# A change to a kernel

A Trainium2 kernel in raw Bass. Each change is traced through the code before it is run; then its result is given, and at the end why.

## The inputs

From the reference program:

~~~python
kernel_name = 'mk_decoder_preln_d4_seqx_r4_610c40'
~~~

The reference program's inputs, by name, type and shape:

~~~text
x: float32 [8, 256, 256]
ctx_1024: float32 [8, 256, 256]
mask_Bx1xSxS2_ik0: int32 [8, 1, 256, 256]
mask_Bx1xS2_ik0: int32 [8, 1, 256]
mask_BxS2_bk1: bool [8, 256]
L0_attn_in_proj_w: float32 [4864, 256]
L0_attn_in_proj_b: float32 [4864]
L0_attn_conv_w: float32 [2304, 4]
L0_attn_dt_bias: float32 [32]
L0_attn_A_log: float32 [32]
L0_attn_L: float32 [32, 15]
L0_attn_D: float32 [32]
L0_attn_norm_w: float32 [2048]
L0_attn_out_proj_w: float32 [256, 2048]
L0_attn_out_proj_b: float32 [256]
L0_xattn_Wq: float32 [256, 256]
L0_xattn_bq: float32 [256]
L0_xattn_Wk: float32 [256, 256]
L0_xattn_bk: float32 [256]
L0_xattn_Wv: float32 [256, 256]
L0_xattn_bv: float32 [256]
L0_xattn_Wo: float32 [256, 256]
L0_xattn_bo: float32 [256]
L0_ffn_gate_w: float32 [8, 256]
L0_ffn_gate_b: float32 [8]
L0_ffn_w1: float32 [8, 256, 256]
L0_ffn_b1: float32 [8, 256]
L0_ffn_w3: float32 [8, 256, 256]
L0_ffn_b3: float32 [8, 256]
L0_ffn_w2: float32 [8, 256, 256]
L0_ffn_b2: float32 [8, 256]
L0_ffn_ws1: float32 [512, 256]
L0_ffn_bs1: float32 [512]
L0_ffn_ws3: float32 [512, 256]
L0_ffn_bs3: float32 [512]
L0_ffn_ws2: float32 [256, 512]
L0_ffn_bs2: float32 [256]
L1_attn_Wq: float32 [256, 256]
L1_attn_Wk: float32 [256, 256]
L1_attn_Wv: float32 [256, 256]
L1_attn_Wo: float32 [256, 256]
L1_attn_bo: float32 [256]
L1_attn_w: float32 [16]
L1_attn_v: float32 [16]
L1_xattn_Wv: float32 [256, 256]
L1_xattn_Wk: float32 [256, 256]
L1_xattn_Wq: float32 [256, 256]
L1_xattn_Wo: float32 [256, 256]
L1_xattn_bo: float32 [256]
L1_ffn_w_gate: float32 [768, 256]
L1_ffn_w_up: float32 [768, 256]
L1_ffn_w_down: float32 [256, 768]
L2_attn_A: float32 [64]
L2_attn_B: float32 [64, 256]
L2_attn_C: float32 [256, 64]
L2_attn_D: float32 [256]
L2_attn_log_dt: float32 [256]
L2_ffn_switch_w: float32 [256, 8]
L2_ffn_switch_b: float32 [8]
L2_ffn_w1: float32 [8, 256, 1024]
L2_ffn_b1: float32 [8, 1024]
L2_ffn_w2: float32 [8, 1024, 256]
L2_ffn_b2: float32 [8, 256]
L3_attn_Wq: float32 [256, 256]
L3_attn_bq: float32 [256]
L3_attn_Wk: float32 [256, 256]
L3_attn_bk: float32 [256]
L3_attn_Wv: float32 [256, 256]
L3_attn_bv: float32 [256]
L3_attn_gamma: float32 [256]
L3_attn_beta: float32 [256]
L3_xattn_Wq: float32 [256, 512]
L3_xattn_Wkv: float32 [256, 1024]
L3_xattn_Wo: float32 [512, 256]
L3_xattn_ln_x_g: float32 [256]
L3_xattn_ln_x_b: float32 [256]
L3_xattn_ln_l_g: float32 [256]
L3_xattn_ln_l_b: float32 [256]
L3_xattn_ln_o_g: float32 [256]
L3_xattn_ln_o_b: float32 [256]
L3_ffn_gate_w: float32 [8, 256]
L3_ffn_we_gate: float32 [8, 256, 256]
L3_ffn_we_up: float32 [8, 256, 256]
L3_ffn_we_down: float32 [8, 256, 256]
L3_ffn_ws_gate: float32 [512, 256]
L3_ffn_ws_up: float32 [512, 256]
L3_ffn_ws_down: float32 [256, 512]
~~~

## The kernel

This version passes the check below. Parts that the changes do not touch are left out, as marked.

~~~python
from contextlib import ExitStack
import numpy as np
import concourse.bass as bass
from concourse import mybir
P = 128
B, T, D = 8, 256, 256
N = B * T
NT = N // P
KD = D // P
TB = T // P
BLK = 512
NBLK = N // BLK
F32 = mybir.dt.float32
I32 = mybir.dt.int32
BF16 = mybir.dt.bfloat16
F32R = mybir.dt.float32r
U8 = mybir.dt.uint8
ACT = mybir.ActivationFunctionType
ALU = mybir.AluOpType
AX = mybir.AxisListType
ROWS = 4
# ... lines 22 to 24 left out
        self.nc, self.tag, self.ctx, self.by_name = nc, tag, ExitStack(), {}
# ... lines 26 to 29 left out
    def clear(self):
        for s in self.by_name.values():
            self.nc.sync.sem_clear(s)
        self.nc.all_engine_barrier()
    def close(self):
        self.ctx.close()
class Ring:
    def __init__(self, sig, name, bufs):
        self.filled, self.emptied, self.bufs = sig(name + "_filled"), sig(name + "_emptied"), bufs
        self.n_in = self.n_out = 0
    def claim(self, eng):
        if self.n_in >= len(self.bufs):
            eng.wait_ge(self.emptied, self.n_in - len(self.bufs) + 1)
        self.n_in += 1
        return self.bufs[(self.n_in - 1) % len(self.bufs)]
    def fill(self, ins):
        ins.then_inc(self.filled, 1)
    def take(self, eng):
        self.n_out += 1
        eng.wait_ge(self.filled, self.n_out)
        return self.bufs[(self.n_out - 1) % len(self.bufs)]
    def empty(self, ins):
        ins.then_inc(self.emptied, 1)
class Chain:
    def __init__(self, eng, sem):
        self.eng, self.sem, self.n = eng, sem, 0
    def link(self, ins):
        self.n += 1
        ins.then_inc(self.sem, 1)
        self.eng.wait_ge(self.sem, self.n)
class Core:
    def __init__(self, nc, ctx, dram):
        self.nc, self.dram = nc, dram
        sb = lambda name, shape, dt=F32: ctx.enter_context(nc.sbuf_tensor(name, shape, dt))
        self.x = sb("x_res", [P, NT, D])
        self.ctx = sb("ctx_tok", [P, NT, D])
        self.ctxT = sb("ctx_feat", [P, KD, N])
        self.xT = sb("x_feat", [P, KD, N])
        self.ident = sb("ident", [P, P])
        self.banks = [ctx.enter_context(nc.psum_tensor(f"bank{i}", [P, BLK], F32)) for i in range(8)]
    def tiles(self, stack, tag):
        return lambda name, shape, dt=F32: stack.enter_context(self.nc.sbuf_tensor(f"{tag}_{name}", shape, dt))
    def load(self, tag, pairs):
        nc, sig = self.nc, Signals(self.nc, tag)
        with nc.Block() as block:
            @block.sync
            def _(sp):
                for dst, src in pairs[0::2]:
                    sp.dma_start(dst, src).then_inc(sig("loaded_sp"), 16)
                sp.wait_ge(sig("loaded_sp"), 16 * len(pairs[0::2]))
            @block.scalar
            def _(act):
                for dst, src in pairs[1::2]:
                    act.dma_start(dst, src).then_inc(sig("loaded_act"), 16)
                if len(pairs) > 1:
                    act.wait_ge(sig("loaded_act"), 16 * len(pairs[1::2]))
# ... lines 86 to 89 left out
    sig = Signals(nc, tag)
    with nc.Block() as block:
        ring = Ring(sig, "turned", c.banks)
        @block.tensor
        def _(pe):
            for n in range(NBLK):
                for k in range(KD):
                    bank = ring.claim(pe)
                    for j in range(4):
                        last = nc.tensor.transpose(bank[:, j * P:(j + 1) * P], src[:, 4 * n + j, k * P:(k + 1) * P], c.ident[:])
                    ring.fill(last)
        @block.scalar
        def _(act):
            for n in range(NBLK):
                for k in range(KD):
                    bank = ring.take(act)
                    ring.empty(nc.scalar.activation(dstT[:, k, n * BLK:(n + 1) * BLK], bank[:], ACT.Copy))
    sig.clear()
    sig.close()
def normalise(c, tag, src, dst=None, dstT=None, gain=None, shift=None, eps=1e-5, loads=()):
    nc = c.nc
    sig = Signals(nc, tag)
    with ExitStack() as stack:
        sb = c.tiles(stack, tag)
        stats = sb("stats", [P, NT, 6])
        mv = sb("mv", [P, NT, 2])
        rstd = sb("rstd", [P, NT, 3])
# ... lines 117 to 120 left out
            def _(sp):
                for to, come_from in loads:
                    sp.dma_start(to, come_from).then_inc(sig("loaded"), 16)
                if loads:
                    sp.wait_ge(sig("loaded"), 16 * len(loads))
# ... lines 126 to 135 left out
                nc.vector.tensor_scalar_add(rstd[:, :, 0], mv[:, :, 1], eps).then_inc(sig("var_eps"), 1)
# ... lines 137 to 172 left out
def mixture(c, tag, n_routed, n_shared, M, gated, top, biases, renorm=False, capacity=None, parts=1, per_turn=2):
    nc = c.nc
    E = n_routed * parts + n_shared
    R = n_routed
    w = c.dram
    F = M * P
    act_fn = ACT.Silu if gated else ACT.Gelu_apprx_tanh
    with ExitStack() as stack:
        sb = c.tiles(stack, tag)
# ... lines 182 to 188 left out
        wh = [sb(f"wh{i}", [P, n_kinds, KD * F], F32R) for i in range(2)]
# ... lines 190 to 258 left out
                def _(sp):
                    fetch(sp, 0, 0, sig("raw0"))
                    fetch(sp, 1, 1, sig("raw1"))
                    sp.wait_ge(sig("raw1"), 16 * n_kinds)
                @block.gpsimd
                def _(pool):
                    pool.wait_ge(sig("raw0"), 16 * n_kinds)
                    split(pool, 0, sig("wh0"), sig("split0"))
                    for n in range(NBLK):
                        pool.wait_ge(sig("xh"), n + 1)
                        cols = slice(n * BLK, (n + 1) * BLK)
                        nc.gpsimd.tensor_tensor(xl[:, :, cols], c.xT[:, :, cols], xh[:, :, cols].bitcast(F32), ALU.subtract)
# ... lines 271 to 338 left out
                def _(pe):
                    for t in range(NT):
                        ring.fill(nc.tensor.matmul(ring.claim(pe)[:, 0:D], combT[:, t, :], down_b[:], start=True, stop=True))
                @block.vector
                def _(dve):
                    for t in range(NT):
                        bank = ring.take(dve)
                        ring.empty(nc.vector.tensor_tensor(c.x[:, t, :], bank[:, 0:D], c.x[:, t, :], ALU.add))
            sig.clear()
            sig.close()
        sig = Signals(nc, tag + "_ex")
        steps = [(i, n) for i in range(per_turn) for n in range(NBLK)]
        passes = ((0, 0), (0, 1), (1, 0))
        def turn(group, more):
            n_split = per_turn if more else per_turn - 1
            with nc.Block() as block:
# ... lines 355 to 426 left out
                def _(dve):
# ... lines 428 to 432 left out
                    def high(s):
                        i, n = steps[s]
                        for m in range(M):
                            q = s * M + m
                            if gated:
                                dve.wait_ge(up_ring.emptied, q + 1)
# ... lines 439 to 444 left out
                                dve.wait_ge(lin_ring.emptied, q + 1)
                            else:
                                dve.wait_ge(up_ring.emptied, q + 1)
                            if s >= 2 and m == 0:
                                dve.wait_ge(out_ring.filled, 2 * (s - 1))
                            nc.vector.tensor_copy(hh[s % 2][:, m, :], h[q % 2][:]).then_inc(sig("hh"), 1)
                    def add_out(s):
                        i, n = steps[s]
                        for half in range(2):
                            bank = out_ring.take(dve)
                            if s and half == 0:
                                dve.wait_ge(out_ring.emptied, 2 * s)
# ... lines 457 to 459 left out
                                                                      scalar=comb_t[:, i, t:t + 1], in1=c.x[:, t, :],
                                                                      op0=ALU.mult, op1=ALU.add)
                            out_ring.empty(last)
                    for s in range(len(steps)):
                        high(s)
                        if s:
                            add_out(s - 1)
                    add_out(len(steps) - 1)
            sig.clear()
        with nc.Fori(0, E // per_turn - 1) as group:
            turn(group, more=True)
        turn(E // per_turn - 1, more=False)
        sig.close()
def layer0_ffn(c):
    mixture(c, "L0f", 8, 2, 2, gated=True, top=2, biases=True)
def layer2_ffn(c):
# ... lines 476 to 835 stand in the diff
    causal = kind == "decay"
    twins = 2 if rows == 16 else 1
    DS = DV * twins
    HT = P // DS
    KC = C // P
    if causal:
        items = [(h, [(0, 0, P), (1, P, 2 * P)]) for h in range(H)]
    elif NK == T:
        items = [(h, [(0, 0, NK), (1, NK, NK)]) for h in range(H)]
    else:
        items = [(h, [(t, 0, NK)]) for h in range(H) for t in range(TB)]
    n, S = len(items), len(items[0][1])
    W = sum(nk for _, _, nk in items[0][1])
    LAG = 4 + twins
    BEHIND = LAG - 2 - causal
    with ExitStack() as stack:
        sb = c.tiles(stack, tag)
        xb = [sb(f"xb{i}", [P, KD, T]) for i in range(2)]
        cb = [sb(f"cb{i}", [P, KD, T]) for i in range(2)]
        qT = [sb(f"qT{i}", [P, MQ, T]) for i in range(2)]
        kT = [sb(f"kT{i}", [P, twins * MQ, NK]) for i in range(2)]
        v = [sb(f"v{i}", [P, KT, twins * C]) for i in range(2)]
        s_sb = [sb(f"s{i}", [P, W]) for i in range(4)]
        p_sb = [sb(f"p{i}", [P, W]) for i in range(LAG)]
        pT = [sb(f"pT{i}", [P, W]) for i in range(3)]
        nmax = [sb(f"nmax{i}", [P, n, S]) for i in range(2)]
        rsum = [sb(f"rsum{i}", [P, n, S]) for i in range(2)]
        bias = [sb(f"bias{i}", [P, TB if kind == "pairs" else 1, NK]) for i in range(2)]
        pairs = []
        wq, wk = sb("wq", [P, KD, MQ * P]), sb("wk", [P, KD, MQ * P])
        wv, wo = sb("wv", [P, KD, C]), sb("wo", [P, KC, D])
        cT = sb("cT", [P, KC, T])
        bo = sb("bo", [P, D])
# ... lines 869 to 875 left out
        if kind == "pairs":
            mask = [sb(f"mask{i}", [P, TB, NK], I32) for i in range(2)]
        if kind == "latent":
            mask = [sb(f"mask{i}", [P, 1, T], U8) for i in range(2)]
            og, ob = sb("og", [P, D]), sb("ob", [P, D])
            stats, mv, rstd = sb("stats", [P, TB, 6]), sb("mv", [P, TB, 2]), sb("rstd", [P, TB, 3])
            pairs += [(og[:], w[f"{tag}_og"].rearrange("(a n) -> a n", a=1).to_broadcast([P, D])),
                      (ob[:], w[f"{tag}_ob"].rearrange("(a n) -> a n", a=1).to_broadcast([P, D]))]
        if kind == "decay":
            rhat = sb("rhat", [P, H, 3 * P])
            dist = sb("dist", [P, 3 * P])
            future = sb("future", [P, P])
            wh, vh, ev = sb("wh", [P, H]), sb("vh", [P, H]), sb("ev", [P, H])
# ... lines 889 to 899 left out
                        nc.vector.tensor_scalar(rhat[:, h, P:], dist[:, P:], wh[:, h:h + 1], -1.0, ALU.mult, ALU.mult).then_inc(sig("minus_wr"), 1)
# ... lines 901 to 907 left out
                def _(act):
                    nc.scalar.activation(ev[:], vh[:], ACT.Exp).then_inc(sig("exped"), 1)
                    for h in range(H):
                        act.wait_ge(sig("minus_wr"), h + 1)
                        nc.scalar.activation(rhat[:, h, P:], rhat[:, h, P:], ACT.Exp, bias=vh[:, h:h + 1]).then_inc(sig("exped"), 1)
# ... lines 913 to 927 left out
                def _(pool):
                    for v_ in v:
                        nc.gpsimd.memset(v_[:], 0.0)
            sig.clear()
            sig.close()
        sig = Signals(nc, tag)
        with nc.Fori(0, B // ROWS) as turn:
            with nc.Block() as block:
# ... lines 936 to 947 left out
                def counts(project, attend, output):
                    before, at = 0, {}
                    for stage in stages:
                        at[stage] = before
                        before += {"project": project, "attend": attend, "output": output}[stage[0]]
                    return at
                t_at = counts(q_banks + v_banks, n, 0)
                s_at = counts(k_banks, n, 0)
                def source(i, r):
                    x_, c_ = xb[r % 2], cb[r % 2]
                    return (c_, i) if kind == "pairs" else (x_, i) if kind == "decay" else ((c_, i) if i < TB else (x_, i - TB))
                def parts(h):
                    p0 = h // twins * twins * rows
                    return p0 // P, h % twins * MQ + p0 // P, slice(p0 % P, p0 % P + twins * rows)
# ... lines 962 to 1098 left out
                def _(dve):
# ... lines 1100 to 1103 left out
                        vec.tensor_copy(cb[r % 2][:], src[:, :, bass.ts(row_of(r), T)]).then_inc(sig("sliced_c"), 1)
# ... lines 1105 to 1109 left out
                            vec.tensor_scalar(b_[:], b_[:], 1e20 * scale, None, ALU.mult).then_inc(sig("bias"), 1)
# ... lines 1111 to 1114 left out
                            vec.tensor_scalar(b_[:, :, 0:T], b_[:, :, 0:T], 3e38, None, ALU.mult).then_inc(sig("bias"), 1)
# ... lines 1116 to 1127 left out
                    def attend(r):
                        def scale_mask(i):
# ... lines 1130 to 1134 left out
                            if causal:
                                ins = vec.scalar_tensor_tensor(out=s[:], in0=bank[:, 0:W], scalar=0.0, in1=rhat[:, h, :],
                                                               op0=ALU.max, op1=ALU.mult)
                            else:
                                ins = vec.scalar_tensor_tensor(out=s[:], in0=bank[:, 0:W], scalar=scale,
# ... lines 1140 to 1160 left out
                        def reciprocal(i):
                            dve.wait_ge(sig("exp"), S * (r * n + i + 1))
                            rs = rsum[r % 2][:, i, :]
                            vec.reciprocal(rs, rs).then_inc(sig("reciprocal"), 1)
# ... lines 1165 to 1174 left out
                    def output(r):
                        xr = c.x[:, bass.ts(row_of(r), TB), :]
                        dve.wait_ge(sig("projected"), r + 1)
                        if r:
                            dve.wait_ge(sig("added"), r)
                        proj = out_bank[:].rearrange("p (t d) -> p t d", t=TB)
                        rowwise = lambda a: a[:].unsqueeze(1).to_broadcast([P, TB, D])
                        if kind == "latent":
# ... lines 1183 to 1188 left out
                            vec.tensor_scalar_add(rstd[:, :, 0], mv[:, :, 1], 1e-5).then_inc(sig("var_eps"), 1)
                            dve.wait_ge(sig("std"), r + 1)
                            ch.link(vec.reciprocal(rstd[:, :, 2], rstd[:, :, 1]))
                            for t in range(TB):
                                last = vec.tensor_scalar(y[:, t, :], proj[:, t, :], mv[:, t, 0:1], rstd[:, t, 2:3], ALU.subtract, ALU.mult)
                            last.then_inc(sig("out_read"), 1)
                            dve.wait_ge(sig("out_read"), r + 1)
                            ch.link(vec.tensor_tensor(y[:], y[:], rowwise(og), ALU.mult))
                            ch.link(vec.tensor_tensor(y[:], y[:], rowwise(ob), ALU.add))
                        else:
                            vec.tensor_tensor(y[:], proj, rowwise(bo), ALU.add).then_inc(sig("out_read"), 1)
                            dve.wait_ge(sig("out_read"), r + 1)
                        vec.tensor_tensor(xr, xr, y[:], ALU.add).then_inc(sig("added"), 1)
                    for stage, r in stages:
                        {"project": project, "attend": attend, "output": output}[stage](r)
            sig.clear()
        sig.close()
def layer1_attn(c):
    softmax_attention(c, "L1a", 16, 16, 2, 2, 16, "decay", 0.25)
# ... lines 1208 to 1215 stand in the diff
        c.ctxn = sb("ctxn", [P, KD, N])
        xn = sb("xn", [P, NT, D])
        affine = sb("affine", [P, 4, KD])
        c.load("L3xn_ld", [(affine[:], c.dram["L3x_ln"])])
        normalise(c, "n3x", c.x, dst=xn)
        normalise(c, "n3y", xn, dstT=c.xT, gain=affine[:, 0, :], shift=affine[:, 1, :])
        softmax_attention(c, "L3x", 8, 64, 4, 4, 64, "latent", 1.0 / 64.0,
                          norm=dict(src=c.ctx, dstT=c.ctxn, gain=affine[:, 2, :], shift=affine[:, 3, :]))
def layer1_ffn(c):
    nc, w = c.nc, c.dram
    I = 768
    MI = I // P
    QMAX = 32767.0
    with ExitStack() as stack:
        sb = c.tiles(stack, "L1f")
# ... lines 1231 to 1234 left out
        def scale_of(ch, vec, t, factor=None):
# ... lines 1236 to 1244 left out
        def quantise(ch, vec, a, t, low=True):
# ... lines 1246 to 1249 left out
        with ExitStack() as inner:
# ... lines 1251 to 1255 left out
            with nc.Block() as block:
                order = ("up", "gate", "down")
                ring = Ring(sig, "wt", c.banks[0:4])
# ... lines 1259 to 1280 left out
                def _(pool):
                    pool.wait_ge(sig("x_max"), 1)
                    nc.gpsimd.partition_all_reduce(s["x"][:, 0:1], s["x"][:, 0:1], P, bass.bass_isa.ReduceOp.max).then_inc(sig("x_all"), 1)
# ... lines 1284 to 1306 left out
        sig = Signals(nc, "L1f_u")
# ... lines 1308 to 1321 left out
                def _(act):
                    for m in range(MI):
                        bank = u_ring.take(act)
                        act.wait_ge(sig("u_max"), m + 1)
                        u_ring.empty(nc.scalar.activation(up[:, m, bass.ts(t, BLK)], bank[:], ACT.Copy, scale=s["x"][:, 1:2]))
# ... lines 1327 to 1409 left out
                def _(act):
                    for m in range(MI):
                        act.wait_ge(sig("gate_q"), m + 1)
                        if m >= 2:
                            act.wait_ge(sig("weighed"), m - 1)
                        nc.scalar.activation(sg[m % 2][:], gate[:, m, :], ACT.Sigmoid, scale=s["gate"][:, 1:2]).then_inc(sig("sigmoid"), 1)
            sig.clear()
            sig.close()
        sig = Signals(nc, "L1f_d")
# ... lines 1419 to 1443 left out
def layer2_attn(c):
    nc, w = c.nc, c.dram
    L, S = 64, 64
    START = (L - 1) // 2
    PAD = L - START - 1
    W = PAD + T + START + 1
    ON_TENSOR, ON_VECTOR, ON_GPSIMD = (list(range(*r)) for r in ((0, 20), (20, 49), (49, L)))
    with ExitStack() as stack:
        sb = c.tiles(stack, "L2a")
# ... lines 1453 to 1466 left out
                def _(pool):
                    nc.gpsimd.memset(u[:], 0.0).then_inc(sig("zeroed"), 1)
                @block.tensor
                def _(pe):
                    for k in range(KD):
                        last = nc.tensor.matmul(c.banks[0][:, 0:S], ones[:], cm[:, k, :], start=(k == 0), stop=(k == KD - 1))
                    last.then_inc(sig("c_sum"), 1)
# ... lines 1474 to 1498 left out
        acc = sb("acc", [P, KD, B, T])
# ... lines 1500 to 1502 left out
        sig = Signals(nc, "L2a")
# ... lines 1504 to 1527 left out
                        nc.gpsimd.tensor_tensor(acc_g[:, k], acc_g[:, k], product[n % 2][:], ALU.add).then_inc(sig("added"), 1)
# ... lines 1529 to 1574 left out
def layer3_attn(c):
    nc, w = c.nc, c.dram
    H, DH = 16, 16
    with ExitStack() as stack:
        sb = c.tiles(stack, "L3a")
        xn = sb("xn", [P, NT, D])
        wqk, wv = sb("wqk", [P, KD, 2 * D]), sb("wv", [P, KD, D])
# ... lines 1582 to 1595 left out
        sig = Signals(nc, "L3a")
# ... lines 1597 to 1723 left out
    H, DH, NA, LAG = 16, 16, 4, 2
    with ExitStack() as stack:
        sb = c.tiles(stack, "L0x")
        wq, wv, wk, wo = (sb(n, [P, KD, D]) for n in ("wq", "wv", "wk", "wo"))
        bq, bv, bk, bo = sb("bq", [P, KD]), sb("bv", [P, KD]), sb("bk", [P, D]), sb("bo", [P, D])
        causal = sb("causal", [P, 3 * P])
        ones, twin = sb("ones", [P, P]), sb("twin", [P, 2])
        xb, cb = ([sb(f"{n}{i}", [P, KD, T]) for i in range(2)] for n in ("xb", "cb"))
# ... lines 1732 to 1738 left out
        cT, y = sb("cT", [P, KD, T]), sb("y", [P, TB, D])
# ... lines 1740 to 1744 left out
        sig = Signals(nc, "L0x_z")
        with nc.Block() as block:
            @block.gpsimd
            def _(pool):
                for k2_ in k2:
                    nc.gpsimd.memset(k2_[:], 0.0)
        sig.close()
        sig = Signals(nc, "L0x")
# ... lines 1753 to 1903 left out
                        vec.tensor_tensor(y[:], out_bank[:].rearrange("p (t d) -> p t d", t=TB), wide(bo), ALU.add).then_inc(sig("out_read"), 1)
                        dve.wait_ge(sig("out_read"), r + 1)
                        xr = c.x[:, bass.ts(row_of(r), TB), :]
                        vec.tensor_tensor(xr, xr, y[:], ALU.add).then_inc(sig("added"), 1)
# ... lines 1908 to 1913 left out
    H, HD, DI, KC = 32, 64, 2048, 4
# ... lines 1915 to 1921 left out
        sb = c.tiles(stack, "L0a")
# ... lines 1923 to 1930 left out
        dh, bo = sb("dh", [P, H]), sb("bo", [P, D])
# ... lines 1932 to 1941 left out
        xb = sb("xb", [P, KD, T])
# ... lines 1943 to 1945 left out
        pre, sp, ex1 = sb("pre", [P, 2, MH, T]), sb("sp", [P, 2, MH, T]), sb("soft", [P, 2, MH, T])
# ... lines 1947 to 1951 left out
        wv = sb("wv", [P, DI])
# ... lines 1953 to 1961 left out
        sig = Signals(nc, "L0a_c")
        with nc.Block() as block:
            @block.scalar
            def _(act):
                nc.scalar.activation(nega[:], nega[:], ACT.Exp).then_inc(sig("a"), 1)
# ... lines 1967 to 1981 left out
        sig = Signals(nc, "L0a")
# ... lines 1983 to 2368 left out
    dist = np.abs(t[:, None] - t[None, :])
# ... lines 2370 to 2447 left out
        sig = Signals(nc, "last")
        with nc.Block() as block:
            @block.sync
            def _(sp):
                sp.dma_start(out, c.x[:]).then_inc(sig("stored"), 16)
                sp.wait_ge(sig("stored"), 16)
# ... lines 2454 to 2459 left out
    dram = {k: nc.dram_tensor(f"in_{k}", v.shape, mybir.dt.from_np(v.dtype), kind="ExternalInput").ap()
            for k, v in arrays.items()}
# ... lines 2462 to 2466 left out
~~~

## The check

Each version is built for the chip and then run in the instruction-level simulator with its race detector on. The run must end, and the outputs must be finite and agree with the reference within bounds. A version can fail by a data race, a semaphore race, a deadlock, NaN or inf, wrong values, a read of memory that it has not written, or a refusal by the build. The simulator fills memory that was never written with NaN and refuses most reads of bytes that still belong to an earlier tile.

## Change 1, to the kernel above

~~~diff
--- before.py
+++ after.py
@@ -476,360 +476,6 @@
     mixture(c, "L2f", 8, 0, 4, gated=False, top=1, biases=True, parts=2, per_turn=4)
 def layer3_ffn(c):
     mixture(c, "L3f", 8, 2, 2, gated=True, top=2, biases=False, renorm=True, capacity=640)
-def out_tail(c, sig, ring, C, heads_out, cT, wo, out_bank):
-    KC = C // P
-    def on_tensor(pe, evacuated):
-        for t in range(TB):
-            pe.wait_ge(sig("heads_out"), t + 1)
-            bank = ring.claim(pe)
-            for k in range(KC):
-                last = c.nc.tensor.transpose(bank[:, k * P:(k + 1) * P], heads_out[:, t, k * P:(k + 1) * P], c.ident[:])
-            ring.fill(last)
-        for t in range(TB):
-            pe.wait_ge(ring.emptied, evacuated + t + 1)
-            for k in range(KC):
-                last = c.nc.tensor.matmul(out_bank[:, t * D:(t + 1) * D], cT[:, k, t * P:(t + 1) * P], wo[:, k, :],
-                                          start=(k == 0), stop=(k == KC - 1))
-        last.then_inc(sig("projected"), 1)
-    def on_scalar(act):
-        for t in range(TB):
-            bank = ring.take(act)
-            ring.empty(c.nc.scalar.activation(cT[:, :, t * P:(t + 1) * P],
-                                              bank[:, 0:C].rearrange("p (k t) -> p k t", k=KC), ACT.Copy))
-    return on_tensor, on_scalar
-def plain_attention(c, tag, H, rows, MQ, KT, DV, kind, scale):
-    nc, w = c.nc, c.dram
-    NK, C = KT * P, H * DV
-    plain = kind == "plain"
-    per_tile = MQ * P // max(rows, 1)
-    step = P * MQ // H if not plain else P
-    with ExitStack() as stack:
-        sb = c.tiles(stack, tag)
-        xb = [sb(f"xb{i}", [P, KD, T]) for i in range(2)]
-        cb = [sb(f"cb{i}", [P, KD, T]) for i in range(2)]
-        qT = None if plain else [sb(f"qT{i}", [P, MQ, T]) for i in range(2)]
-        kT = None if plain else [sb(f"kT{i}", [P, MQ, NK]) for i in range(2)]
-        v = [sb(f"v{i}", [P, KT, C]) for i in range(2)]
-        s_sb = [sb(f"s{i}", [P, NK]) for i in range(3)]
-        p_sb = [sb(f"p{i}", [P, NK]) for i in range(3)]
-        pT = [sb(f"pT{i}", [P, NK]) for i in range(3)]
-        nmax = [sb(f"nmax{i}", [P, TB * H]) for i in range(2)]
-        rsum = [sb(f"rsum{i}", [P, TB, H]) for i in range(2)]
-        heads_out = sb("heads_out", [P, TB, C])
-        bias = [sb(f"bias{i}", [P, TB if kind == "pairs" else 1, NK]) for i in range(2)]
-        pairs = []
-        if not plain:
-            wq, wk = sb("wq", [P, KD, MQ * P]), sb("wk", [P, KD, MQ * P])
-            wv, wo = sb("wv", [P, KD, C]), sb("wo", [P, C // P, D])
-            cT = sb("cT", [P, C // P, T])
-            bo = sb("bo", [P, D])
-            y = sb("y", [P, TB, D])
-            pairs += [(wq[:], w[f"{tag}_wq"]), (wk[:], w[f"{tag}_wk"]), (wv[:], w[f"{tag}_wv"]), (wo[:], w[f"{tag}_wo"])]
-            if kind != "latent":
-                pairs += [(bo[:], w[f"{tag}_bo"].rearrange("(a n) -> a n", a=1).to_broadcast([P, D]))]
-        if kind == "pairs":
-            mask = [sb(f"mask{i}", [P, TB, NK], I32) for i in range(2)]
-        if kind == "plain":
-            mask = [sb(f"mask{i}", [P, 1, NK], I32) for i in range(2)]
-        if kind == "latent":
-            mask = [sb(f"mask{i}", [P, 1, T], U8) for i in range(2)]
-            og, ob = sb("og", [P, D]), sb("ob", [P, D])
-            stats, mv, rstd = sb("stats", [P, TB, 6]), sb("mv", [P, TB, 2]), sb("rstd", [P, TB, 3])
-            pairs += [(og[:], w[f"{tag}_og"].rearrange("(a n) -> a n", a=1).to_broadcast([P, D])),
-                      (ob[:], w[f"{tag}_ob"].rearrange("(a n) -> a n", a=1).to_broadcast([P, D]))]
-        if kind == "decay":
-            rhat = sb("rhat", [P, H, 3 * P])
-            dist = sb("dist", [P, 3 * P])
-            future = sb("future", [P, P])
-            wh, vh, ev = sb("wh", [P, H]), sb("vh", [P, H]), sb("ev", [P, H])
-            pairs += [(dist[:], w["distance"]), (future[:], w["future_neg"]),
-                      (wh[:], w[f"{tag}_w"].rearrange("(a n) -> a n", a=1).to_broadcast([P, H])),
-                      (vh[:], w[f"{tag}_v"].rearrange("(a n) -> a n", a=1).to_broadcast([P, H]))]
-        if pairs:
-            c.load(tag + "_ld", pairs)
-        if kind == "decay":
-            sig = Signals(nc, tag + "_rh")
-            with nc.Block() as block:
-                @block.vector
-                def _(dve):
-                    for h in range(H):
-                        last = nc.vector.tensor_scalar(rhat[:, h, :], dist[:], wh[:, h:h + 1], -1.0, ALU.mult, ALU.mult)
-                    last.then_inc(sig("minus_wr"), 1)
-                    dve.wait_ge(sig("exped"), H + 1)
-                    ch = Chain(dve, sig("dve_chain"))
-                    ch.link(nc.vector.tensor_scalar(rhat[:], rhat[:], 1.0, None, ALU.add))
-                    ch.link(nc.vector.reciprocal(rhat[:], rhat[:]))
-                    ch.link(nc.vector.tensor_scalar(ev[:], ev[:], 1.0, scale, ALU.add, ALU.mult))
-                    for h in range(H):
-                        last = nc.vector.tensor_scalar(rhat[:, h, :], rhat[:, h, :], ev[:, h:h + 1], None, ALU.mult)
-                @block.scalar
-                def _(act):
-                    nc.scalar.activation(ev[:], vh[:], ACT.Exp).then_inc(sig("exped"), 1)
-                    act.wait_ge(sig("minus_wr"), 1)
-                    for h in range(H):
-                        nc.scalar.activation(rhat[:, h, :], rhat[:, h, :], ACT.Exp,
-                                             bias=vh[:, h:h + 1]).then_inc(sig("exped"), 1)
-            sig.clear()
-            sig.close()
-        sig = Signals(nc, tag)
-        with nc.Fori(0, B // ROWS) as turn:
-            with nc.Block() as block:
-                s_ring = Ring(sig, "s", c.banks[0:3])
-                t_ring = Ring(sig, "t", c.banks[3:5])
-                acc = c.banks[5:7]
-                out_bank = c.banks[7]
-                items = [(t, h) for t in range(TB) for h in range(H)]
-                n = len(items)
-                causal = kind == "decay"
-                keys = lambda t: (t + 1) * P if causal else NK
-                row_of = lambda r: turn * ROWS + r
-                q_banks = 0 if plain else MQ // 2
-                k_banks = 0 if plain else MQ * (NK // T) // 2
-                v_banks = 0 if plain else KT
-                KC = C // P
-                stages = []
-                for r in range(ROWS):
-                    stages += [("project", r)] if r == 0 else []
-                    stages += [("attend", r)] + ([("project", r + 1)] if r + 1 < ROWS else []) + [("output", r)]
-                def counts(project, attend, output):
-                    before, at = 0, {}
-                    for stage in stages:
-                        at[stage] = before
-                        before += {"project": project, "attend": attend, "output": output}[stage[0]]
-                    return at
-                t_at = counts(q_banks + v_banks, n, 0 if plain else TB)
-                s_at = counts(k_banks, n, 0)
-                def source(i, r):
-                    x_, c_ = xb[r % 2], cb[r % 2]
-                    return (c_, i) if kind == "pairs" else (x_, i) if kind == "decay" else ((c_, i) if i < TB else (x_, i - TB))
-                def parts(h):
-                    if plain:
-                        return [(k, slice(0, P)) for k in range(KD)]
-                    p0 = h * step
-                    return [(p0 // P, slice(p0 % P, p0 % P + rows))]
-                @block.sync
-                def _(sp):
-                    for r in range(ROWS if kind != "decay" else 0):
-                        if r >= 2:
-                            sp.wait_ge(sig("bias"), r - 1)
-                        if kind == "pairs":
-                            sp.dma_start(mask[r % 2][:], w["mask_pairs"][row_of(r)]).then_inc(sig(f"mask{r % 2}"), 16)
-                        if kind == "plain":
-                            sp.dma_start(mask[r % 2][:, 0, :], w["mask_keys"][row_of(r)].to_broadcast([P, NK])).then_inc(sig(f"mask{r % 2}"), 16)
-                        if kind == "latent":
-                            sp.dma_start(mask[r % 2][:, 0, :], w["mask_bool"][row_of(r)].to_broadcast([P, T])).then_inc(sig(f"mask{r % 2}"), 16)
-                @block.tensor
-                def _(pe):
-                    def project(r):
-                        pe.wait_ge(sig("sliced_x"), r + 1)
-                        pe.wait_ge(sig("sliced_c"), r + 1)
-                        if plain:
-                            return
-                        for i in range(0, MQ, 2):
-                            bank = t_ring.claim(pe)
-                            for m in range(i, i + 2):
-                                for k in range(KD):
-                                    last = nc.tensor.matmul(bank[:, (m - i) * T:(m - i + 1) * T], wq[:, k, m * P:(m + 1) * P],
-                                                            xb[r % 2][:, k, :], start=(k == 0), stop=(k == KD - 1))
-                            t_ring.fill(last)
-                        for i in range(0, MQ * (NK // T), 2):
-                            bank = s_ring.claim(pe)
-                            for j in (i, i + 1):
-                                m, part = j % MQ, j // MQ
-                                src = source(part * TB, r)[0]
-                                for k in range(KD):
-                                    last = nc.tensor.matmul(bank[:, (j - i) * T:(j - i + 1) * T], wk[:, k, m * P:(m + 1) * P],
-                                                            src[:, k, :], start=(k == 0), stop=(k == KD - 1))
-                            s_ring.fill(last)
-                        for i in range(KT):
-                            bank = t_ring.claim(pe)
-                            src, j = source(i, r)
-                            for k in range(KD):
-                                last = nc.tensor.matmul(bank[:, 0:C], src[:, k, j * P:(j + 1) * P], wv[:, k, :],
-                                                        start=(k == 0), stop=(k == KD - 1))
-                            t_ring.fill(last)
-                    def attend(r):
-                        qT_, kT_, v_ = (xb[r % 2], cb[r % 2], v[r % 2]) if plain else (qT[r % 2], kT[r % 2], v[r % 2])
-                        if plain:
-                            pe.wait_ge(sig("sliced_v"), r + 1)
-                        else:
-                            pe.wait_ge(t_ring.emptied, t_at["project", r] + q_banks)
-                            pe.wait_ge(s_ring.emptied, s_at["project", r] + k_banks)
-                        for i in range(n + 3):
-                            if i < n:
-                                t, h = items[i]
-                                bank = s_ring.claim(pe)
-                                pp = parts(h)
-                                for j, (m, ps) in enumerate(pp):
-                                    last = nc.tensor.matmul(bank[:, 0:keys(t)], qT_[ps, m, t * P:(t + 1) * P], kT_[ps, m, 0:keys(t)],
-                                                            start=(j == 0), stop=(j == len(pp) - 1))
-                                s_ring.fill(last)
-                            if 2 <= i < n + 2:
-                                j = i - 2
-                                bank = t_ring.claim(pe)
-                                pe.wait_ge(sig("exp"), r * n + j + 1)
-                                p_ = p_sb[(r * n + j) % 3]
-                                for kt in range(keys(items[j][0]) // P):
-                                    last = nc.tensor.transpose(bank[:, kt * P:(kt + 1) * P], p_[:, kt * P:(kt + 1) * P], c.ident[:])
-                                t_ring.fill(last)
-                            if i >= 3:
-                                j = i - 3
-                                t, h = items[j]
-                                if h == 0 and r:
-                                    pe.wait_ge(sig("heads_out"), TB * (r - 1) + t + 1)
-                                pe.wait_ge(t_ring.emptied, t_at["attend", r] + j + 1)
-                                nkt = keys(t) // P
-                                for kt in range(nkt):
-                                    last = nc.tensor.matmul(acc[t][:, h * DV:(h + 1) * DV], pT[(r * n + j) % 3][:, kt * P:(kt + 1) * P],
-                                                            v_[:, kt, h * DV:(h + 1) * DV], start=(kt == 0), stop=(kt == nkt - 1))
-                                last.then_inc(sig("weighted"), 1)
-                    def output(r):
-                        if plain:
-                            return
-                        for t in range(TB):
-                            pe.wait_ge(sig("heads_out"), TB * r + t + 1)
-                            bank = t_ring.claim(pe)
-                            for k in range(KC):
-                                last = nc.tensor.transpose(bank[:, k * P:(k + 1) * P], heads_out[:, t, k * P:(k + 1) * P], c.ident[:])
-                            t_ring.fill(last)
-                        if r:
-                            pe.wait_ge(sig("out_read"), r)
-                        for t in range(TB):
-                            pe.wait_ge(t_ring.emptied, t_at["output", r] + t + 1)
-                            for k in range(KC):
-                                last = nc.tensor.matmul(out_bank[:, t * D:(t + 1) * D], cT[:, k, t * P:(t + 1) * P], wo[:, k, :],
-                                                        start=(k == 0), stop=(k == KC - 1))
-                        last.then_inc(sig("projected"), 1)
-                    for stage, r in stages:
-                        {"project": project, "attend": attend, "output": output}[stage](r)
-                @block.scalar
-                def _(act):
-                    def project(r):
-                        nc.scalar.activation(xb[r % 2][:], c.xT[:, :, bass.ts(row_of(r), T)], ACT.Copy).then_inc(sig("sliced_x"), 1)
-                        if plain:
-                            nc.scalar.activation(v[r % 2][:], c.ctx[:, bass.ts(row_of(r), TB), :], ACT.Copy).then_inc(sig("sliced_v"), 1)
-                            return
-                        for i in range(0, MQ, 2):
-                            bank = t_ring.take(act)
-                            t_ring.empty(nc.scalar.activation(qT[r % 2][:, i:i + 2, :], bank[:].rearrange("p (m t) -> p m t", m=2), ACT.Copy))
-                        for i in range(KT):
-                            bank = t_ring.take(act)
-                            t_ring.empty(nc.scalar.activation(v[r % 2][:, i, :], bank[:, 0:C], ACT.Copy))
-                    def attend(r):
-                        for i in range(n + 1):
-                            if i < n:
-                                t, h = items[i]
-                                nk, g = keys(t), r * n + i
-                                act.wait_ge(s_ring.emptied, s_at["attend", r] + i + 1)
-                                nc.scalar.activation(p_sb[g % 3][:, 0:nk], s_sb[g % 3][:, 0:nk], ACT.Exp, bias=nmax[r % 2][:, i:i + 1],
-                                                     accum_out=rsum[r % 2][:, t, h:h + 1]).then_inc(sig("exp"), 1)
-                            if i >= 1:
-                                j = i - 1
-                                nk, g = keys(items[j][0]), r * n + j
-                                if g >= 3:
-                                    act.wait_ge(sig("weighted"), g - 2)
-                                bank = t_ring.take(act)
-                                t_ring.empty(nc.scalar.activation(pT[g % 3][:, 0:nk], bank[:, 0:nk], ACT.Copy))
-                    def output(r):
-                        if plain:
-                            return
-                        for t in range(TB):
-                            bank = t_ring.take(act)
-                            t_ring.empty(nc.scalar.activation(cT[:, :, t * P:(t + 1) * P],
-                                                              bank[:, 0:C].rearrange("p (k t) -> p k t", k=KC), ACT.Copy))
-                        if kind == "latent":
-                            act.wait_ge(sig("var_eps"), r + 1)
-                            nc.scalar.activation(rstd[:, :, 1], rstd[:, :, 0], ACT.Sqrt).then_inc(sig("std"), 1)
-                    for stage, r in stages:
-                        {"project": project, "attend": attend, "output": output}[stage](r)
-                @block.vector
-                def _(dve):
-                    ch = Chain(dve, sig("dve_chain"))
-                    vec = nc.vector
-                    def project(r):
-                        src = c.ctxn if kind == "latent" else c.ctxT
-                        vec.tensor_copy(cb[r % 2][:], src[:, :, bass.ts(row_of(r), T)]).then_inc(sig("sliced_c"), 1)
-                        if kind != "decay":
-                            dve.wait_ge(sig(f"mask{r % 2}"), 16 * (r // 2 + 1))
-                        b_, m_ = bias[r % 2], mask[r % 2] if kind != "decay" else None
-                        if kind == "pairs":
-                            ch.link(vec.tensor_scalar(b_[:], m_[:], 0.0, -1.0, ALU.not_equal, ALU.add))
-                            vec.tensor_scalar(b_[:], b_[:], 1e20 * scale, None, ALU.mult).then_inc(sig("bias"), 1)
-                            dve.wait_ge(sig("bias"), r + 1)
-                        if kind == "plain":
-                            vec.tensor_scalar(b_[:], m_[:], -1e9, None, ALU.mult).then_inc(sig("bias"), 1)
-                            dve.wait_ge(sig("bias"), r + 1)
-                        if kind == "latent":
-                            vec.memset(b_[:, :, T:NK], 0.0)
-                            ch.link(vec.tensor_scalar(b_[:, :, 0:T], m_[:], 0.0, -1.0, ALU.not_equal, ALU.add))
-                            vec.tensor_scalar(b_[:, :, 0:T], b_[:, :, 0:T], 3e38, None, ALU.mult).then_inc(sig("bias"), 1)
-                            dve.wait_ge(sig("bias"), r + 1)
-                        if not plain:
-                            for i in range(0, MQ * (NK // T), 2):
-                                bank = s_ring.take(dve)
-                                m, part = i % MQ, i // MQ
-                                s_ring.empty(vec.tensor_copy(kT[r % 2][:, m:m + 2, part * T:(part + 1) * T],
-                                                             bank[:].rearrange("p (m t) -> p m t", m=2)))
-                    def attend(r):
-                        for i, (t, h) in enumerate(items):
-                            bank = s_ring.take(dve)
-                            nk, g = keys(t), r * n + i
-                            s = s_sb[g % 3]
-                            if g >= 3:
-                                dve.wait_ge(sig("exp"), g - 2)
-                            if kind == "decay":
-                                f = rhat[:, h, 0:P] if t == 0 else rhat[:, h, P:3 * P]
-                                ch.link(vec.scalar_tensor_tensor(out=s[:, 0:nk], in0=bank[:, 0:nk], scalar=0.0, in1=f,
-                                                                 op0=ALU.max, op1=ALU.mult))
-                                ch.link(vec.tensor_tensor(s[:, nk - P:nk], s[:, nk - P:nk], future[:], ALU.add))
-                            else:
-                                ch.link(vec.scalar_tensor_tensor(out=s[:], in0=bank[:, 0:NK], scalar=scale,
-                                                                 in1=bias[r % 2][:, t if kind == "pairs" else 0, :], op0=ALU.mult, op1=ALU.add))
-                            s_ring.empty(vec.tensor_reduce(nmax[r % 2][:, i:i + 1], s[:, 0:nk], AX.X, ALU.max, negate=True))
-                    def output(r):
-                        rs = rsum[r % 2]
-                        if plain and r:
-                            dve.wait_ge(sig("added"), r)
-                        for t in range(TB):
-                            dve.wait_ge(sig("weighted"), r * n + H * (t + 1))
-                            ch.link(vec.reciprocal(rs[:, t, :], rs[:, t, :]))
-                            vec.tensor_tensor(heads_out[:, t, :].rearrange("p (h d) -> p h d", h=H),
-                                              acc[t][:, 0:C].rearrange("p (h d) -> p h d", h=H),
-                                              rs[:, t, :].unsqueeze(2).to_broadcast([P, H, DV]), ALU.mult).then_inc(sig("heads_out"), 1)
-                        xr = c.x[:, bass.ts(row_of(r), TB), :]
-                        if plain:
-                            dve.wait_ge(sig("heads_out"), TB * (r + 1))
-                            vec.tensor_tensor(xr, xr, heads_out[:], ALU.add).then_inc(sig("added"), 1)
-                            return
-                        dve.wait_ge(sig("projected"), r + 1)
-                        if r:
-                            dve.wait_ge(sig("added"), r)
-                        proj = out_bank[:].rearrange("p (t d) -> p t d", t=TB)
-                        rowwise = lambda a: a[:].unsqueeze(1).to_broadcast([P, TB, D])
-                        if kind == "latent":
-                            for t in range(TB):
-                                last = vec.bn_stats(stats[:, t, :], proj[:, t, :])
-                            ch.link(last)
-                            for t in range(TB):
-                                last = vec.bn_aggr(mv[:, t, :], stats[:, t, :])
-                            ch.link(last)
-                            vec.tensor_scalar_add(rstd[:, :, 0], mv[:, :, 1], 1e-5).then_inc(sig("var_eps"), 1)
-                            dve.wait_ge(sig("std"), r + 1)
-                            ch.link(vec.reciprocal(rstd[:, :, 2], rstd[:, :, 1]))
-                            for t in range(TB):
-                                last = vec.tensor_scalar(y[:, t, :], proj[:, t, :], mv[:, t, 0:1], rstd[:, t, 2:3], ALU.subtract, ALU.mult)
-                            last.then_inc(sig("out_read"), 1)
-                            dve.wait_ge(sig("out_read"), r + 1)
-                            ch.link(vec.tensor_tensor(y[:], y[:], rowwise(og), ALU.mult))
-                            ch.link(vec.tensor_tensor(y[:], y[:], rowwise(ob), ALU.add))
-                        else:
-                            vec.tensor_tensor(y[:], proj, rowwise(bo), ALU.add).then_inc(sig("out_read"), 1)
-                            dve.wait_ge(sig("out_read"), r + 1)
-                        vec.tensor_tensor(xr, xr, y[:], ALU.add).then_inc(sig("added"), 1)
-                    for stage, r in stages:
-                        {"project": project, "attend": attend, "output": output}[stage](r)
-            sig.clear()
-        sig.close()
 def softmax_attention(c, tag, H, rows, MQ, KT, DV, kind, scale, norm=None):
     nc, w = c.nc, c.dram
     NK, C = KT * P, H * DV
@@ -1208,8 +854,115 @@
 def layer1_xattn(c):
     softmax_attention(c, "L1x", 16, 16, 2, 2, 16, "pairs", 0.25)
 def layer2_xattn(c):
+    nc, w = c.nc, c.dram
     normalise(c, "n2x", c.x, dstT=c.xT)
-    plain_attention(c, "L2x", 1, 0, 2, 2, 256, "plain", 1.0 / 16.0)
+    with ExitStack() as stack:
+        sb = c.tiles(stack, "L2x")
+        xb, cb = ([sb(f"{n}{i}", [P, KD, T]) for i in range(2)] for n in ("xb", "cb"))
+        v = [sb(f"v{i}", [P, TB, D]) for i in range(2)]
+        mask = [sb(f"mask{i}", [P, T], I32) for i in range(2)]
+        bias = [sb(f"bias{i}", [P, T]) for i in range(2)]
+        scores, prob, probT = ([sb(f"{n}{i}", [P, T]) for i in range(3)] for n in ("scores", "prob", "probT"))
+        nmax, rsum = sb("nmax", [P, TB * ROWS]), sb("rsum", [P, TB * ROWS])
+        y = [sb(f"y{i}", [P, D]) for i in range(2)]
+        sig = Signals(nc, "L2x")
+        with nc.Fori(0, B // ROWS) as turn:
+            with nc.Block() as block:
+                s_ring = Ring(sig, "s", c.banks[0:3])
+                t_ring = Ring(sig, "t", c.banks[3:5])
+                o_ring = Ring(sig, "o", c.banks[5:8])
+                row_of = lambda r: turn * ROWS + r
+                items = [(r, t) for r in range(ROWS) for t in range(TB)]
+                n = len(items)
+                @block.sync
+                def _(sp):
+                    for r in range(ROWS):
+                        if r >= 2:
+                            sp.wait_ge(sig("bias"), r - 1)
+                        sp.dma_start(mask[r % 2][:], w["mask_keys"][row_of(r)].to_broadcast([P, T])).then_inc(sig(f"mask{r % 2}"), 16)
+                @block.tensor
+                def _(pe):
+                    for i in range(n + 3):
+                        if i < n:
+                            r, t = items[i]
+                            pe.wait_ge(sig("sliced_x"), r + 1)
+                            pe.wait_ge(sig("sliced_c"), r + 1)
+                            bank = s_ring.claim(pe)
+                            for k in range(KD):
+                                last = nc.tensor.matmul(bank[:, 0:T], xb[r % 2][:, k, t * P:(t + 1) * P], cb[r % 2][:, k, :],
+                                                        start=(k == 0), stop=(k == KD - 1))
+                            s_ring.fill(last)
+                        if 2 <= i < n + 2:
+                            j = i - 2
+                            bank = t_ring.claim(pe)
+                            pe.wait_ge(sig("exp"), j + 1)
+                            for k in range(TB):
+                                last = nc.tensor.transpose(bank[:, k * P:(k + 1) * P], prob[j % 3][:, k * P:(k + 1) * P], c.ident[:])
+                            t_ring.fill(last)
+                        if i >= 3:
+                            j = i - 3
+                            bank = o_ring.claim(pe)
+                            pe.wait_ge(t_ring.emptied, j + 1)
+                            pe.wait_ge(sig("sliced_v"), items[j][0] + 1)
+                            for k in range(TB):
+                                last = nc.tensor.matmul(bank[:, 0:D], probT[j % 3][:, k * P:(k + 1) * P], v[items[j][0] % 2][:, k, :],
+                                                        start=(k == 0), stop=(k == TB - 1))
+                            o_ring.fill(last)
+                @block.scalar
+                def _(act):
+                    for i in range(n + 1):
+                        if i < n and items[i][1] == 0:
+                            r = items[i][0]
+                            if r >= 2:
+                                act.wait_ge(o_ring.filled, TB * (r - 1))
+                            nc.scalar.activation(xb[r % 2][:], c.xT[:, :, bass.ts(row_of(r), T)], ACT.Copy).then_inc(sig("sliced_x"), 1)
+                            nc.scalar.activation(v[r % 2][:], c.ctx[:, bass.ts(row_of(r), TB), :], ACT.Copy).then_inc(sig("sliced_v"), 1)
+                        if i < n:
+                            act.wait_ge(sig("max"), i + 1)
+                            nc.scalar.activation(prob[i % 3][:], scores[i % 3][:], ACT.Exp, bias=nmax[:, i:i + 1],
+                                                 accum_out=rsum[:, i:i + 1]).then_inc(sig("exp"), 1)
+                        if i >= 1:
+                            j = i - 1
+                            if j >= 3:
+                                act.wait_ge(o_ring.filled, j - 2)
+                            bank = t_ring.take(act)
+                            t_ring.empty(nc.scalar.activation(probT[j % 3][:], bank[:, 0:T], ACT.Copy))
+                @block.vector
+                def _(dve):
+                    ch = Chain(dve, sig("dve_chain"))
+                    vec = nc.vector
+                    def add(i):
+                        r, t = items[i]
+                        bank = o_ring.take(dve)
+                        ch.link(vec.reciprocal(rsum[:, i:i + 1], rsum[:, i:i + 1]))
+                        o_ring.empty(vec.tensor_scalar(y[i % 2][:], bank[:, 0:D], rsum[:, i:i + 1], None, ALU.mult))
+                        dve.wait_ge(o_ring.emptied, i + 1)
+                        xr = c.x[:, bass.ts(row_of(r) * TB + t, 1), :].rearrange("p a d -> p (a d)")
+                        vec.tensor_tensor(xr, xr, y[i % 2][:], ALU.add).then_inc(sig("added"), 1)
+                    for i, (r, t) in enumerate(items):
+                        if t == 0:
+                            if r >= 2:
+                                dve.wait_ge(s_ring.filled, TB * (r - 1))
+                            vec.tensor_copy(cb[r % 2][:], c.ctxT[:, :, bass.ts(row_of(r), T)]).then_inc(sig("sliced_c"), 1)
+                            dve.wait_ge(sig(f"mask{r % 2}"), 16 * (r // 2 + 1))
+                            vec.tensor_scalar(bias[r % 2][:], mask[r % 2][:], -1e9, None, ALU.mult).then_inc(sig("bias"), 1)
+                            dve.wait_ge(sig("bias"), r + 1)
+                        bank = s_ring.take(dve)
+                        if i >= 3:
+                            dve.wait_ge(sig("exp"), i - 2)
+                        s_ring.empty(vec.scalar_tensor_tensor(out=scores[i % 3][:], in0=bank[:, 0:T], scalar=1.0 / 16.0, in1=bias[r % 2][:],
+                                                              op0=ALU.mult, op1=ALU.add))
+                        dve.wait_ge(s_ring.emptied, i + 1)
+                        vec.tensor_reduce(nmax[:, i:i + 1], scores[i % 3][:], AX.X, ALU.max, negate=True).then_inc(sig("max"), 1)
+                        if i >= 3:
+                            if i >= 5:
+                                dve.wait_ge(sig("added"), i - 4)
+                            add(i - 3)
+                    for i in range(n - 3, n):
+                        dve.wait_ge(sig("added"), i - 1)
+                        add(i)
+            sig.clear()
+        sig.close()
 def layer3_xattn(c):
     with ExitStack() as stack:
         sb = c.tiles(stack, "L3xn")
~~~

### Trace

1. The diff, hunk by hunk.
 - Hunk 1 deletes `out_tail` and `plain_attention`, with all their rings, waits and tiles.
 - Hunk 2 replaces the body of `layer2_xattn`. After `normalise(c, "n2x", c.x, dstT=c.xT)` it allocates `xb`, `cb`, `v`, `mask`, `bias` (two each), `scores`, `prob`, `probT` (three each), `nmax`, `rsum` and `y` (two).
 - Its rings are `s` on banks 0 to 2, `t` on banks 3 to 4 and `o` on banks 5 to 7.
 - Its further semaphores are `mask0`, `mask1`, `bias`, `sliced_x`, `sliced_c`, `sliced_v`, `max`, `exp`, `added` and `dve_chain`.
 - The items are (r, t): n = ROWS * TB = 4 * 2 = 8, in the order (0,0), (0,1), (1,0), (1,1), (2,0), and so on.

2. Deleted names. The only printed call of `plain_attention` was in `layer2_xattn`, and it goes with the diff. Callers of `out_tail` may stand in left-out lines, and nothing printed calls it. `softmax_attention` is kept.

3. Operands. `mask` is [P, T] int32 and is filled from `w["mask_keys"][row_of(r)].to_broadcast([P, T])`, the width that NK = 2 * 128 = 256 gave before. Score output `bank[:, 0:T]` is 256 fp32, 1 KiB, inside one bank. Transposes write two 128-column blocks. The output is D = 256 columns. PSUM is written by TensorE only and read by ScalarE and VectorE, as the Trainium skill's PSUM page allows. `xr` has shape [P, 1, D] flattened to [P, D], matching `y`. These are legal.

4. Mask traffic. For r = 2, `sp.wait_ge(sig("bias"), r - 1)` waits for 1, so `mask[0]` is rewritten only after row 0's bias op has read it. `mask0` is at 16 when VectorE waits for 16, and its second DMA follows that wait through `bias`. One transfer at a time uses each mask semaphore, so the Trainium skill's warning on shared DMA semaphores does not bite. This closes.

5. First trips on the scalar queue. The ACT loop is `for i in range(n + 1)`.
 - i = 0: `items[0]` is (0,0), so `xb[0]` and `v[0]` are copied; `sliced_x` = 1, `sliced_v` = 1. It then waits `max` >= 1 and does exp 0; `exp` = 1.
 - i = 1: `items[1][1]` is 1, so no slice. It waits `max` >= 2 and does exp 1; `exp` = 2. Then `if i >= 1` holds with j = 0, and `bank = t_ring.take(act)` waits `t_filled` >= 1.
 - i = 2: `items[2]` is (1,0); only here is `sliced_x` raised to 2.

6. First trips on the tensor queue.
 - i = 0: waits `sliced_x` >= 1 and `sliced_c` >= 1, scores item 0, `s_filled` = 1.
 - i = 1: r is still 0, scores item 1, `s_filled` = 2. Neither later branch runs, since `2 <= i` fails.
 - i = 2: `r, t = items[i]` gives (1,0), and `pe.wait_ge(sig("sliced_x"), r + 1)` waits for 2. After that come the scores of item 2, and only then `if 2 <= i < n + 2`, with j = 0, whose transposes end in `t_ring.fill(last)`, making `t_filled` = 1.

7. Question: do steps 5 and 6 form a cycle? TensorE at i = 2 waits for `sliced_x` = 2 before it can issue the transposes of item 0. ScalarE produces `sliced_x` = 2 in its trip i = 2, after the end of trip i = 1. Trip i = 1 ends in the take of item 0's transposes, which waits `t_filled` >= 1. That increment comes from TensorE's trip i = 2, behind the wait on `sliced_x`.
 Each wait stands in its engine's own instruction stream ahead of the other's increment. The waits are issued by `pe.wait_ge` and by `eng.wait_ge` in `take`, and later instructions of a stream do not pass them. The pull-ahead of LDWEIGHTS described by the Trainium skill concerns weight loads ahead of in-flight matmuls, and so does not supply the missing fill.

8. Question: can another engine raise either semaphore? `sig("sliced_x")` is incremented only by the `xb` activation on ScalarE. `t_ring.filled` is incremented only through `t_ring.fill(last)` on TensorE. `Ring.take` sets `n_out` to 1 on the first call, so the wait is for 1, not 0. The semaphores start this pass unused under their tag, since `Signals(nc, "L2x")` is made just before. Nothing breaks the cycle.

9. The vector queue at that point. At i = 0 it copies `cb[0]`, builds `bias[0]`, forms scores and max 0; at i = 1 it does max 1; so `max` = 2, and ScalarE does get through exp 1. At i = 2 it copies `cb[1]` (`sliced_c` = 2), builds `bias[1]`, and then waits `s_filled` >= 3, which TensorE's stopped trip would give. It is stuck too. The sync queue can still load the masks of rows 2 and 3, and no increment of theirs reaches the cycle.

10. Does something fail before this stop? `scores[0]` is read by the max after `dve.wait_ge(s_ring.emptied, i + 1)`. `nmax` is read by exp after `max`. `prob[0]` and `prob[1]` have one writer. `bias[0]` is read after its own `bias` wait. All bytes read so far are written: `xb`, `cb` and `v` by the copies, from `c.xT`, `c.ctxT` and `c.ctx`, the same sources as the deleted code. No race or unwritten read appears in these trips.

11. Remaining places, briefly. Even without the stop at row 1, row 2 would meet the same shape: ScalarE's `act.wait_ge(o_ring.filled, TB * (r - 1))` for 2 at its i = 4, with the matching output matmul at TensorE's i = 4 behind `sliced_x` >= 3. The `y` reuse closes: `add(2)` at i = 5 waits `added` >= 1, and `add(5)` in the tail waits 4. `probT[0]` is rewritten at j = 3 after `o_ring.filled` >= 1.

12. Weighing. One fault is found: TensorE at item (1,0) and ScalarE at the end of trip 1 wait on each other. It follows from fixed stream order with constants TB = 2 and a two-item transpose lag, so it holds on every schedule. It is met in the first turn, before any output of this layer, and nothing in the traced trips fails sooner. The forecast is a deadlock.

Verdict before the run: it deadlocks (chance of passing: 2 in 100).

### Result

The version deadlocked.

~~~text
DeadlockException: Deadlock detected!
simulate(): machine quiescent with 8 timeline(s) still parked — deadlock:
  Core 0: PE waits for ACT, ACT waits for PE.
  The program has branches, so an instruction said to be still to come may never run.
  Core 0: PE is stuck at I-12363 (EventSemaphore, just before kernel.py:892): L2x_sliced_x (Sem204) is 1 and must be >= 2. ACT I-12468 (Activation, kernel.py:918) adds 1 on each pass of its loop, and ACT is stuck in that loop at I-12483; 3 more instructions would add to it.
  Core 0: ACT is stuck at I-12483 (Activation, kernel.py:929): L2x_t_filled (Sem192) is 0 and must be >= 1. PE I-12368 (Matmult, kernel.py:900) would add 1, but comes 4 instructions after I-12363, where PE is stuck; 7 more instructions would add to it.
  Core 0: SP is stuck at I-12789 (EventSemaphore, just before kernel.py:32): barrier_Pool_Activation_PE_DVE_SP_release (Sem97) is 0 and must be >= 1. PL I-12792 (EventSemaphore) would add 4, but comes 1 instruction after I-12791, where PL is stuck; 34 more instructions would add to it.
  Core 0: DVE is stuck at I-12606 (TensorScalarPtr, kernel.py:953): L2x_s_filled (Sem166) is 2 and must be >= 3. PE I-12357 (Matmult, kernel.py:892) adds 1 on each pass of its loop, and PE is stuck in that loop at I-12363; 7 more instructions would add to it.
  Core 0: PL is stuck at I-12791 (EventSemaphore): barrier_Pool_Activation_PE_DVE_SP_gather (Sem96) is 1 and must be >=
~~~

## Trying a fix

Steps 5 to 7 found this cycle: PE awaits `L2x_sliced_x` >= 2 (is 1), ACT awaits `L2x_t_filled` >= 1 (is 0). `xb` must be sliced one item earlier. Step 11's row 2 cycle needs its guard moved to `s_ring.filled`; only `v` needs `o_ring.filled`.

~~~diff
--- before.py
+++ after.py
@@ -911,10 +911,16 @@
                 @block.scalar
                 def _(act):
+                    def slice_x(r):
+                        if r >= 2:
+                            act.wait_ge(s_ring.filled, TB * (r - 1))
+                        nc.scalar.activation(xb[r % 2][:], c.xT[:, :, bass.ts(row_of(r), T)], ACT.Copy).then_inc(sig("sliced_x"), 1)
+                    slice_x(0)
                     for i in range(n + 1):
+                        if i + 1 < n and items[i + 1][1] == 0:
+                            slice_x(items[i + 1][0])
                         if i < n and items[i][1] == 0:
                             r = items[i][0]
                             if r >= 2:
                                 act.wait_ge(o_ring.filled, TB * (r - 1))
-                            nc.scalar.activation(xb[r % 2][:], c.xT[:, :, bass.ts(row_of(r), T)], ACT.Copy).then_inc(sig("sliced_x"), 1)
                             nc.scalar.activation(v[r % 2][:], c.ctx[:, bass.ts(row_of(r), TB), :], ACT.Copy).then_inc(sig("sliced_v"), 1)
                         if i < n:
~~~

ScalarE slices item i + 1's row in trip i, before the take that needs TensorE's trip i + 1. For row 2 the `xb` guard needs only scores 0 and 1. The `v` copy at trip 4 waits for output 1, which TensorE reaches with `sliced_x` already 3 and the take of item 1 done in ScalarE's trip 2. Rows 2 and 3 keep their reuse guards. The remaining risk is a fault in trips the deadlock hid, since none of them has run yet. Chance of passing: 88 in 100.

The patched version passed the check.

The run confirms that the check passes with the `xb` copy one item ahead and its guard on `s_ring.filled`; a chip was not run. The patch cures the fault: both wait cycles are gone, and the lag, the rings and the two `xb` and `v` buffers stay. It gives up no part of the change, and the only wait it adds is the one that guards the reuse of `xb`. The early slice and the moved guard were run only together, so neither is proven alone.

## Why change 1 failed

The deciding rule, from the code's program order, is that an engine cannot pass its own wait, so the copy that feeds a row's scores must stand ahead of any wait served behind those scores. The deleted code kept this by its `stages`: on both engines `("project", r + 1)` followed the whole of `("attend", r)`. A chip would hang too (not run): the Trainium skill's hang page names unsatisfiable semaphore waits as a cause.

The trace in hindsight. The forecast was right. Step 7 decided it, and step 9's vector stop at `s_filled` >= 3 is also confirmed. Step 11's second cycle at row 2 recounts correctly (`o_filled` reaches 2 only in TensorE trip 4, behind `sliced_x` >= 3), but no run shows it alone. The patched version lacks it, since `xb` no longer waits for `o_filled`. Step 2 leaves callers of `out_tail` to unseen lines; the build reached simulation, and the patched version passed, so nothing there stopped it.

To carry over. When a rewritten pipeline runs across row boundaries, walk each engine's stream over the first boundary: the copy feeding the next row's first matmul must be issued before any wait whose increment stands behind that matmul, and buffer reuse must allow that lead.
